# A change to a kernel

A Trainium2 kernel in raw Bass. Each change is traced through the code before it is run; then its result is given, and at the end why.

## The inputs

From the reference program:

~~~python
kernel_name = 'mk_adj_preln_d1_adj_256_28811c'
_drawn_inputs = setup_inputs
def setup_inputs(seed: int = 0):
    np.random.seed(seed)
    _w = jnp.asarray
    def _rec_inputs():
        import jax
        import jax.numpy as jnp
        _gk = jax.random.key(seed)
        x = -0.0005207 + 1.001 * jax.random.normal(jax.random.fold_in(_gk, 1), (8192, 256), jnp.float32)
        _w = (1.0 + jnp.arange(8192, dtype=jnp.float32)) ** -0.5
        _w = _w / _w.mean()
        _pij = jnp.clip(0.000488281 * _w[:, None] * _w[None, :], 0.0, 1.0)
        _a = jax.random.uniform(jax.random.fold_in(_gk, 2), (8192, 8192)) < _pij
        adj = _a.astype(jnp.int32)
        return x, adj
    x, adj = _rec_inputs()
    def _L0_gnn_setup():
        import jax, jax.numpy as jnp
        import numpy as np
        N, IN_DIM, OUT_DIM = (8192, 256, 256)
        NEG_INF = -1000000000.0
        key = jax.random.key(seed)
        k1, k2, k3, k4 = jax.random.split(key, 4)
        X = jax.random.normal(k1, (N, IN_DIM), dtype=jnp.float32)
        A = jax.random.randint(k2, (N, N), 0, 2).astype(jnp.int32)
        W_fc = jax.random.normal(k3, (IN_DIM, OUT_DIM), dtype=jnp.float32) * (1.0 / np.sqrt(IN_DIM))
        b_fc = jnp.zeros((OUT_DIM,), dtype=jnp.float32)
        w_att = jax.random.normal(k4, (2 * OUT_DIM,), dtype=jnp.float32) * (1.0 / np.sqrt(2 * OUT_DIM))
        b_att = jnp.zeros((), dtype=jnp.float32)
        return {'X': X, 'A': A, 'W_fc': W_fc, 'b_fc': b_fc, 'w_att': w_att, 'b_att': b_att}
    _L0_gnn_all = _L0_gnn_setup()
    _L0_gnn_in = {k: v for k, v in _L0_gnn_all.items() if k in ('W_fc', 'b_fc', 'w_att', 'b_att', )}
    del _L0_gnn_all
    return {
        "x": x,
        "adj": adj,
        "L0_gnn_W_fc": _L0_gnn_in["W_fc"],
        "L0_gnn_b_fc": _L0_gnn_in["b_fc"],
        "L0_gnn_w_att": _L0_gnn_in["w_att"],
        "L0_gnn_b_att": _L0_gnn_in["b_att"],
    }
def setup_inputs(seed=0):
    import zlib
    import numpy as np
    out = dict(_drawn_inputs(seed))
    spreads = {'L0_gnn_b_fc': (0.0, 0.1)}
    factors = {}
    for name, (base, spread) in spreads.items():
        noise = np.random.default_rng([zlib.crc32(name.encode()), seed]).standard_normal(out[name].shape)
        drawn = base * np.exp(spread * noise) if base else spread * noise
        out[name] = jnp.asarray(drawn.astype(out[name].dtype))
    for name, factor in factors.items():
        out[name] = (out[name] * factor).astype(out[name].dtype)
    return out
~~~

## The kernel

This version passes the check below. Parts that the changes do not touch are left out, as marked.

~~~python
from contextlib import ExitStack
import concourse.bass as bass
from concourse import mybir
ALU = mybir.AluOpType
ACT = mybir.ActivationFunctionType
AX = mybir.AxisListType
F32, F16, I32 = mybir.dt.float32, mybir.dt.float16, mybir.dt.int32
F8, BF16 = mybir.dt.float8e4, mybir.dt.bfloat16
P = 128
N = 8192
D = 256
NT = N // P
KH = D // P
LN_EPS = 1e-5
NV = D + 1
NE = D + 2
PITCH = 264
HIGH = PITCH
GT = 4
NG = NT // GT
DC = GT // 2
Q = 4
QP = P // Q
F = P // QP
CW = N // Q
PACK = 4
CWORDS = CW // PACK
PAIRS = NT // 2
QUARTER_ORDER = (0, 2, 1, 3)
RAW_TILES = 4
RAW = RAW_TILES * F
AHEAD = 6
# ... lines 33 to 40 stand in the diff
TOP = 32768.0
TINY = 1e-20
RSTD_STEPS = 5
EPI_STEPS = 7
NEG_INF = -1e9
MAX_SPREAD = 6.0
MAX_DEPTH = 1e8
MIN_G, MAX_G = 1e-12, 1e15
GEN_STEPS = 7
def build(nc, x, adj, w_fc, b_fc, w_att, b_att, scratch, out):
    with ExitStack() as ctx:
        def sb(name, shape, dt=F32):
            return ctx.enter_context(nc.sbuf_tensor(name, shape, dt))
        def sem(name):
            return ctx.enter_context(nc.semaphore(name))
        g_mem = sb("g_mem", [P, SHIFT + NT, PITCH])
        raw = sb("raw", [P, RAW, CW], BF16)
# ... lines 58 to 70 stand in the diff
        g_part = sb("g_part", [P, GT, D])
        ident = sb("ident", [P, P])
        ones_n = sb("ones_n", [P, P])
        eps = sb("eps", [P, 1])
        w_norm_sq = sb("w_norm_sq", [P, 1])
        w_norm = sb("w_norm", [P, 1])
        g_bound = sb("g_bound", [P, 1])
        inv_bound = sb("inv_bound", [P, 1])
# ... lines 79 to 85 stand in the diff
        direct = sb("direct", [P, 1], I32)
        neg_m = sb("neg_m", [P, 1])
        s_dst = sb("s_dst", [P, NT])
        e = sb("e", [P, NT])
        es = sb("es", [P, NT])
        den = sb("den", [P, 1])
        rden = sb("rden", [P, 1])
        lonely = sb("lonely", [P, 1])
        e_sums = sb("e_sums", [P, 2])
        late = sb("late", [P, 3 * GT, D])
        g_ext = g_mem[:, SHIFT:]
        slots = g_mem[:].rearrange("p t c -> p (t c)").bitcast(F16).rearrange("p (t c) -> p t c", c=2 * PITCH)
        low, high = slots[:, :, 0:D], slots[:, :, HIGH:HIGH + D]
        high_e = slots[:, :, HIGH:HIGH + D + 2]
# ... lines 100 to 108 stand in the diff
        base = late[:, 9]
        g_sum, g_mean = late[:, 10], late[:, 11]
        w_work = turned[:, RING - 1].rearrange("p t f b -> p (t f b)").bitcast(F32).rearrange("p (j k d) -> p j k d", j=4, k=KH)
        w_prod, w_sq = w_work[:, 0:2], w_work[:, 2]
        gen_adj = raw[:, 0:2 * F].rearrange("p f c -> p (f c)").bitcast(I32)
        gen_edge = gen_adj.bitcast(F32)
        gen_scores = raw[:, 2 * F:RAW].rearrange("p f c -> p (f c)").bitcast(F32)
        gen_blocks = gen_scores.rearrange("p (a t) -> p t a", t=NT)
        gen_s_dst = turned[:].rearrange("p h t f b -> p (h t f b)").bitcast(F32)
        gen_turned = y_t[:, :, 0:P]
        row_max, neg_row_max = den, lonely
        acc = ctx.enter_context(nc.psum_tensor("acc", [P, RING, 512], F32))
# ... lines 121 to 128 stand in the diff
        ident_ready = sem("ident_ready")
        consts = sem("consts")
        w_ready = sem("w_ready")
        w_sq_ready = sem("w_sq_ready")
        norms_psum = sem("norms_psum")
        norm_max = sem("norm_max")
        norm_root = sem("norm_root")
        bound_step = sem("bound_step")
        stats_done = sem("stats_done")
        var_ready = sem("var_ready")
        std_ready = sem("std_ready")
        rstd_step = sem("rstd_step")
        neg_mean_ready = sem("neg_mean_ready")
        y_dve = sem("y_dve")
        y_act = sem("y_act")
        yt_psum = sem("yt_psum")
        yt_ready = sem("yt_ready")
        g_psum = sem("g_psum")
        g_ready = sem("g_ready")
        part_sum = sem("part_sum")
        g_sum_ready = sem("g_sum_ready")
# ... lines 150 to 155 stand in the diff
        e_ready = sem("e_ready")
# ... lines 157 to 164 stand in the diff
        epi_step = sem("epi_step")
        out_ready = sem("out_ready")
        shift_step = sem("shift_step")
        check_step = sem("check_step")
        gen_setup = sem("gen_setup")
        gen_scratch = sem("gen_scratch")
        gen_s_dst_in = sem("gen_s_dst_in")
        gen_adj_in = sem("gen_adj_in")
        gen_x_in = sem("gen_x_in")
# ... lines 174 to 181 left out
        x_groups = x.rearrange("(p g n) d -> g p n d", p=P, n=GT)
        x_tiles = x.rearrange("(i p) d -> i p d", p=P)
        out_tiles = out.rearrange("(i p) d -> i p d", p=P)
        adj_quarters = adj.rearrange("(i f b) (q c) -> i q b f c", f=F, b=QP, q=Q)
# ... lines 186 to 188 left out
        def load_tile(i, slot):
            for q in QUARTER_ORDER:
                nc.gpsimd.dma_start(raw[q * QP:(q + 1) * QP, F * slot:F * (slot + 1)], adj_quarters[i, q]).then_inc(raw_in[slot], 16)
        def wait(eng, s, count):
            if not isinstance(count, int) or count > 0:
                eng.wait_ge(s, count)
        def is_direct(eng):
            eng.wait_ge(check_step, 6)
            return eng.value_load(direct[0:1, 0:1], min_val=0, max_val=1)
# ... lines 198 to 213 stand in the diff
            def store(i, slot):
                sp.wait_ge(out_ready, i + 1)
                sp.dma_start(out_tiles[i], y_out[:, slot]).then_inc(stored[slot], 16)
            def direct_rows():
                for i in range(RING):
                    load_residual(i, i)
                with sp.Fori(0, NT // RING - 1) as w:
                    for n in range(RING):
                        store(RING * w + n, n)
# ... lines 223 to 225 left out
                for slot in range(RING):
                    sp.wait_ge(stored[slot], 16 * (NT // RING))
            def general_rows():
                sp.wait_ge(s_dst_kept, 1)
                sp.dma_start(scratch.rearrange("(p t) -> p t", t=NT), s_dst[:]).then_inc(gen_scratch, 16)
                sp.wait_ge(gen_scratch, 16)
                sp.wait_ge(transposed, FIRST_ROWS * F)
                sp.dma_start(gen_s_dst, scratch.partition_broadcast(P)).then_inc(gen_s_dst_in, 16)
                for slot in range(RAW_TILES):
                    sp.wait_ge(raw_in[slot], 16 * Q * (1 + (slot < AHEAD - RAW_TILES)))
                def row_tile(w):
                    wait(sp, gen_step, GEN_STEPS * (w - 1) + 4)
                    sp.dma_start(gen_adj, adj_rows[w]).then_inc(gen_adj_in, 16)
                    wait(sp, gen_out, w)
                    sp.dma_start(x_res[:, 0], x_rows[w]).then_inc(gen_x_in, 16)
                    sp.wait_ge(gen_out, w + 1)
                    sp.dma_start(out_rows[w], y_out[:, 0]).then_inc(gen_stored, 16)
                row_tile(0)
                with sp.Fori(1, NT) as w:
                    row_tile(w)
                sp.wait_ge(gen_stored, 16 * NT)
            with sp.If(is_direct(sp) > 0):
                direct_rows()
            with sp.Else():
# ... lines 250 to 293 stand in the diff
                    for n in range(RAW_TILES):
                        next_tile(RAW_TILES * w + n, n)
        @block.tensor
# ... lines 297 to 324 stand in the diff
            pe.wait_ge(w_ready, 1)
            two_groups(0)
            pe.wait_ge(w_sq_ready, 1)
            pe.wait_ge(consts, 2)
            for k in range(KH):
                mm = nc.tensor.matmul(side_acc[:, 0, 0:D], ones_n[:], w_sq[:, k], start=(k == 0), stop=(k == KH - 1))
            mm.then_inc(norms_psum, 1)
# ... lines 332 to 337 stand in the diff
                    return nc.tensor.matmul(acc[:, bank, 0:D], turned_t, low[:, t], start=False, stop=False)
                def high_product():
                    return nc.tensor.matmul(acc[:, bank, 0:D + 2], turned_t, high_e[:, t], start=(t == 0), stop=(t == NT - 1))
                if t == 0:
                    high_product()
                    return low_product()
                low_product()
                return high_product()
# ... lines 346 to 354 stand in the diff
                        for t in range(first, end):
                            mm = products(row, row, t)
                        if end == NT:
                            mm.then_inc(summed, 1)
                    if end == NT - LAST_PIECE:
                        pe.wait_ge(g_sum_ready, 1)
                        nc.tensor.matmul(side_acc[:, 1, 0:D], ones_n[:], g_sum, start=True, stop=True).then_inc(g_mean_psum, 1)
                def row_tile(i, bank, slot):
                    pe.wait_ge(transposed, F * (i + 1))
                    wait(pe, out_ready, i - RING + 1)
                    pe.nop(nofuse=True)
                    for t in range(NT):
                        mm = products(bank, slot, t)
                    mm.then_inc(summed, 1)
                for i in range(FIRST_ROWS, RING):
                    row_tile(i, i, i)
                with pe.Fori(1, NT // RING) as w:
                    for n in range(RING):
                        row_tile(RING * w + n, n, n)
            def general_products():
                pe.wait_ge(g_ready, NT)
                pe.wait_ge(gen_setup, 2)
                def row_tile(w):
                    pe.wait_ge(gen_exp, w + 1)
                    wait(pe, gen_out, w)
                    for t in range(NT + 1):
                        if t < NT:
                            wait(pe, gen_turn_ready, NT * w + t - 1)
                            nc.tensor.transpose(turn_acc[:, t % 2, 0:P], gen_blocks[:, t], ident[:]).then_inc(gen_turn_psum, 1)
                        if t > 0:
                            pe.wait_ge(gen_turn_ready, NT * w + t)
                            nc.tensor.matmul(acc[:, 0, 0:NV], gen_turned[:, (t - 1) % 2], g_ext[:, t - 1, 0:NV],
                                             start=(t == 1), stop=(t == NT)).then_inc(gen_product, 1)
                row_tile(0)
                with pe.Fori(1, NT) as w:
                    row_tile(w)
            with pe.If(is_direct(pe) > 0):
                direct_products()
            with pe.Else():
                general_products()
        @block.scalar
# ... lines 396 to 435 stand in the diff
                    group(w, k)
            for k in range(2):
# ... lines 438 to 474 stand in the diff
                    nc.scalar.activation(gen_scores, gen_scores, ACT.Exp, bias=neg_row_max[:, 0:1]).then_inc(gen_exp, 1)
                    for t in range(NT):
                        act.wait_ge(gen_turn_psum, NT * w + t + 1)
                        wait(act, gen_product, NT * w + t - 1)
                        nc.scalar.activation(gen_turned[:, t % 2], turn_acc[:, t % 2, 0:P], ACT.Copy).then_inc(gen_turn_ready, 1)
                row_tile(0)
                with act.Fori(1, NT) as w:
                    row_tile(w)
            with act.If(is_direct(act) > 0):
                direct_parts()
            with act.Else():
                general_exponentials()
        @block.vector
# ... lines 488 to 501 stand in the diff
                    nc.vector.reciprocal(group_rstd, std[:, GT * g:GT * (g + 1)]).then_inc(rstd_step, 1)
# ... lines 503 to 540 stand in the diff
                                                              in1=wa_b[:, half * D:(half + 1) * D],
                                                              scale=1.0, scalar=0.0, op0=ALU.mult, op1=ALU.add,
                                                              accum_out=w_ext[:, k, D + j:D + j + 1])
                last.then_inc(w_ready, 1)
            def squares():
# ... lines 546 to 551 stand in the diff
                                                   accum_out=shift_terms[:, 1 + j:2 + j]).then_inc(shift_step, 1)
                dve.wait_ge(shift_step, 2)
                nc.vector.tensor_reduce(row_shift[:], shift_terms[:], AX.X, ALU.add).then_inc(shift_step, 1)
            def largest_norm():
                dve.wait_ge(norms_psum, 1)
                nc.vector.tensor_reduce(w_norm_sq[:], side_acc[:, 0, 0:D], AX.X, ALU.max).then_inc(norm_max, 1)
            def bound():
                dve.wait_ge(norm_root, 1)
                nc.vector.tensor_scalar(g_bound[:], w_norm[:], TINY, None, ALU.max).then_inc(bound_step, 1)
# ... lines 561 to 563 left out
                nc.vector.tensor_scalar(e_scale[:], inv_bound[:], TOP, None, ALU.mult).then_inc(bound_step, 1)
            def make_mask(i, f, slot, use):
                dve.wait_ge(raw_in[slot], 16 * Q * use)
                wait(dve, transposed, F * (i - 1) + f + 1)
                dve.nop(nofuse=True)
                nc.vector.tensor_scalar(mask[:, f], raw[:, F * slot + f], 0.0, None, ALU.is_gt, saturate=False).then_inc(masked, 1)
            def transpose_mask(i, slot, f):
                dve.wait_ge(masked, F * i + f + 1)
                wait(dve, summed, i - RING + 1)
                nc.vector.transpose(turned[:, slot, :, f], words[:, f]).then_inc(transposed, 1)
            def first_masks(j):
                i, f = j // (2 * F), j % F
                if j // F % 2 == 0:
# ... lines 577 to 606 stand in the diff
            nc.vector.tensor_scalar(spread, extremes_all[:, 0:1], extremes_all[:, 1:2], MAX_SPREAD, ALU.add, ALU.is_le).then_inc(check_step, 1)
            dve.wait_ge(bound_step, 3)
            dve.wait_ge(e_ready, 1)
            nc.vector.tensor_scalar(es[:], e[:], e_scale[:, 0:1], None, ALU.mult).then_inc(es_ready, 1)
            nc.vector.tensor_scalar(e_high, e[:], TOP, None, ALU.mult).then_inc(es_ready, 1)
            dve.wait_ge(es_ready, 2)
            nc.vector.scalar_tensor_tensor(e_low, e[:], TOP, e_high, ALU.mult, ALU.subtract).then_inc(es_ready, 1)
            dve.wait_ge(shift_step, 3)
            nc.vector.scalar_tensor_tensor(depth, extremes_all[:, 1:2], extremes_all[:, 2:3], row_shift[:],
                                           ALU.add, ALU.subtract).then_inc(check_step, 1)
# ... lines 617 to 621 left out
            nc.vector.tensor_reduce(direct[:], checks[:], AX.X, ALU.min).then_inc(check_step, 1)
            def low_part(t):
                dve.wait_ge(hi_ready, t + 1)
                nc.vector.scalar_tensor_tensor(low[:, t], g_ext[:, t, 0:D], es[:, bass.ds(t, 1)], high[:, t],
                                               ALU.mult, ALU.subtract).then_inc(lo_dve, 1)
            def epilogue(w, n):
                i = RING * w + n
                dve.wait_ge(x_res_in[n], 16 * (w + 1))
                nc.vector.tensor_tensor(shifted, x_res[:, n], b_all[:], ALU.add).then_inc(epi_step, 1)
                dve.wait_ge(summed, i + 1)
                nc.vector.tensor_copy(e_sums[:], acc[:, n, D:NE]).then_inc(epi_step, 1)
                dve.wait_ge(epi_step, EPI_STEPS * i + 2)
                nc.vector.tensor_scalar(lonely[:], e_sums[:, 0:1], 0.0, None, ALU.is_equal).then_inc(epi_step, 1)
                nc.vector.tensor_scalar(den[:], e_sums[:, 0:1], e_sums[:, 1:2], TINY, ALU.add, ALU.max).then_inc(epi_step, 1)
                dve.wait_ge(epi_step, EPI_STEPS * i + 4)
                nc.vector.tensor_scalar(den[:], den[:], inv_bound[:, 0:1], None, ALU.mult).then_inc(epi_step, 1)
                dve.wait_ge(epi_step, EPI_STEPS * i + 5)
                nc.vector.reciprocal(rden[:], den[:]).then_inc(epi_step, 1)
                nc.vector.scalar_tensor_tensor(base, g_mean, lonely[:, 0:1], shifted, ALU.mult, ALU.add).then_inc(epi_step, 1)
                dve.wait_ge(epi_step, EPI_STEPS * i + 7)
                wait(dve, stored[n], 16 * w)
                nc.vector.scalar_tensor_tensor(y_out[:, n], acc[:, n, 0:D], rden[:, 0:1], base,
                                               ALU.mult, ALU.add).then_inc(out_ready, 1)
            def ring(w):
                for n in range(RING):
                    i = RING * w + n
                    for f in range(F):
                        make_mask(i, f, n, w + 1)
                    epilogue(w - 1, n)
                    for f in range(F):
# ... lines 652 to 674 stand in the diff
                for n in range(RING):
# ... lines 676 to 683 stand in the diff
                def row_tile(w):
                    dve.wait_ge(gen_adj_in, 16 * (w + 1))
                    nc.vector.tensor_scalar(gen_edge, gen_adj, 0.0, None, ALU.is_gt).then_inc(gen_step, 1)
                    dve.wait_ge(gen_step, GEN_STEPS * w + 1)
                    wait(dve, gen_product, NT * w)
                    nc.vector.scalar_tensor_tensor(gen_scores, gen_s_dst, e[:, bass.ds(w, 1)], gen_edge,
                                                   ALU.add, ALU.mult).then_inc(gen_step, 1)
                    dve.wait_ge(gen_step, GEN_STEPS * w + 2)
                    nc.vector.tensor_scalar(gen_edge, gen_edge, 1.0, -NEG_INF, ALU.subtract, ALU.mult).then_inc(gen_step, 1)
                    dve.wait_ge(gen_step, GEN_STEPS * w + 3)
                    nc.vector.tensor_tensor(gen_scores, gen_scores, gen_edge, ALU.add).then_inc(gen_step, 1)
                    dve.wait_ge(gen_step, GEN_STEPS * w + 4)
                    nc.vector.tensor_reduce(row_max[:], gen_scores, AX.X, ALU.max).then_inc(gen_step, 1)
                    dve.wait_ge(gen_step, GEN_STEPS * w + 5)
                    nc.vector.tensor_scalar(neg_row_max[:], row_max[:], -1.0, None, ALU.mult).then_inc(gen_step, 1)
                    dve.wait_ge(gen_x_in, 16 * (w + 1))
                    nc.vector.tensor_tensor(shifted, x_res[:, 0], b_all[:], ALU.add).then_inc(gen_step, 1)
# ... lines 701 to 704 left out
                    wait(dve, gen_stored, 16 * w)
                    nc.vector.scalar_tensor_tensor(y_out[:, 0], acc[:, 0, 0:D], rden[:, 0:1], shifted,
                                                   ALU.mult, ALU.add).then_inc(gen_out, 1)
                row_tile(0)
                with dve.Fori(1, NT) as w:
# ... lines 710 to 715 left out
def kernel(**inputs):
# ... lines 717 to 727 left out
    args.append(nc.dram_tensor("scratch", (N,), F32, kind="Internal").ap())
    args.append(nc.dram_tensor("out", (N, D), F32, kind="ExternalOutput").ap())
# ... lines 730 to 732 left out
~~~

## The check

Each version is built for the chip and then run in the instruction-level simulator with its race detector on. The run must end, and the outputs must be finite and agree with the reference within bounds. A version can fail by a data race, a semaphore race, a deadlock, NaN or inf, wrong values, a read of memory that it has not written, or a refusal by the build. The simulator fills memory that was never written with NaN and refuses most reads of bytes that still belong to an earlier tile.

## Change 1, to the kernel above

~~~diff
--- before.py
+++ after.py
@@ -33,8 +33,9 @@
 RING = 4
 UNROLL = 8
 FIRST_ROWS = 3
-POOL_PART = 2
-DVE_PARTS = [0, 1, 3]
+PAIRS_G = GT // 2
+STATS_AFTER = {0: (1,), 1: (2,), 2: (3,), 3: (4, 5), 4: (6,), 5: (7, 8), 6: (9,), 7: (10,), 9: (11,), 11: (12,), 12: (13,), 13: (14,), 14: (15,)}
+EARLY_STEPS = [0] * 7 + [2, 3, 2, 3, 1, 1, 1, 1, 3]
 LAST_PIECE = 12
 PIECES = [(0, 2), (2, 4)] + [(t, t + 4) for t in range(4, NT - LAST_PIECE, 4)] + [(NT - LAST_PIECE, NT)]
 SHIFT = 8
@@ -58,13 +59,13 @@
         mask = sb("mask", [P, F, CW], F8)
         turned = sb("turned", [P, RING, CWORDS // QP, F, QP], I32)
         stats = sb("stats", [P, GT, 6])
-        mean_var = sb("mean_var", [P, 2, GT, 2])
-        neg_mean = sb("neg_mean", [P, 2, GT - DC])
+        mean_var = sb("mean_var", [P, NG, GT, 2])
+        neg_mean = sb("neg_mean", [P, NG, GT - DC])
         std = sb("std", [P, NT])
         rstd = sb("rstd", [P, NT])
         var_eps = sb("var_eps", [P, GT])
         newton = sb("newton", [P, GT])
-        y_t = sb("y_t", [P, 2, NE])
+        y_t = sb("y_t", [P, 2, 2 * D])
         w_ext = sb("w_ext", [P, KH, NE])
         wa_b = sb("wa_b", [P, 2 * D])
         b_all = sb("b_all", [P, D])
@@ -79,7 +80,8 @@
         e_scale = sb("e_scale", [P, 1])
         extremes = sb("extremes", [P, 3])
         least = sb("least", [P, 2])
-        extremes_all = sb("extremes_all", [P, 3])
+        max_row = sb("max_row", [3, 1])
+        max_diag = sb("max_diag", [3, 3])
         shift_terms = sb("shift_terms", [P, 3])
         row_shift = sb("row_shift", [P, 1])
         checks = sb("checks", [P, 4])
@@ -100,9 +102,6 @@
         e_high, e_low = slots[:, 0:NT, HIGH + D], slots[:, 0:NT, HIGH + D + 1]
         words = mask[:].rearrange("p f c -> p (f c)").bitcast(I32).rearrange("p (f a t) -> p f t a", f=F, a=QP)
         at = turned[:].rearrange("p h t f b -> p (h t f b)").bitcast(F8).rearrange("p (h t m r) -> p h t m r", h=RING, m=P, r=PACK)
-        x_in = [g_mem[:, GT * k:GT * (k + 1)].rearrange("p t c -> p (t c)")[:, 0:GT * D].rearrange("p (n d) -> p n d", n=GT)
-                for k in range(2)]
-        scaled = y_t[:, :, 0:D]
         y = late[:, 0:2 * GT].rearrange("p (k n) d -> p k n d", k=2)
         x_res, y_out = late[:, 0:RING], late[:, RING:2 * RING]
         shifted = late[:, 8]
@@ -121,8 +120,11 @@
         turn_acc = ctx.enter_context(nc.psum_tensor("turn_acc", [P, 2, 512], F32))
         side_acc = ctx.enter_context(nc.psum_tensor("side_acc", [P, 2, 512], F32))
         g_acc = acc
+        extremes_all = side_acc[:, 1, D:D + 3]
         weights_in = sem("weights_in")
-        x_in_s = [[sem(f"x_in_{k}_{who}") for who in ("dve", "act")] for k in range(2)]
+        biases_in = sem("biases_in")
+        x_in = [sem(f"x_in_{g}") for g in range(NG)]
+        x_first_in = sem("x_first_in")
         raw_in = [sem(f"raw_in_{k}") for k in range(RAW_TILES)]
         x_res_in = [sem(f"x_res_in_{k}") for k in range(RING)]
         stored = [sem(f"stored_{k}") for k in range(RING)]
@@ -150,6 +152,8 @@
         g_mean_psum = sem("g_mean_psum")
         g_mean_ready = sem("g_mean_ready")
         extremes_ready = sem("extremes_ready")
+        extremes_turned = sem("extremes_turned")
+        max_step = sem("max_step")
         extremes_all_ready = sem("extremes_all_ready")
         neg_m_ready = sem("neg_m_ready")
         s_dst_kept = sem("s_dst_kept")
@@ -157,8 +161,6 @@
         es_ready = sem("es_ready")
         hi_ready = sem("hi_ready")
         lo_dve = sem("lo_dve")
-        scaled_ready = sem("scaled_ready")
-        lo_pool = sem("lo_pool")
         masked = sem("masked")
         transposed = sem("transposed")
         summed = sem("summed")
@@ -198,16 +200,10 @@
         block = ctx.enter_context(nc.Block())
         @block.sync
         def _(sp):
-            def load_x(w):
-                for k in range(2):
-                    wait(sp, y_dve, DC * (2 * w + k - 1))
-                    sp.dma_start(x_in[k][:, 0:DC], x_groups[2 * w + k][:, 0:DC]).then_inc(x_in_s[k][0], 16)
-                    wait(sp, y_act, (GT - DC) * (2 * w + k - 1))
-                    sp.dma_start(x_in[k][:, DC:GT], x_groups[2 * w + k][:, DC:GT]).then_inc(x_in_s[k][1], 16)
-            for w in range(2):
-                load_x(w)
-            with sp.Fori(2, NG // 2) as w:
-                load_x(w)
+            sp.dma_start(g_ext[:, 0:DC, 0:D], x_groups[0][:, 0:DC]).then_inc(x_first_in, 16)
+            sp.dma_start(g_ext[:, DC:GT, 0:D], x_groups[0][:, DC:GT]).then_inc(x_in[0], 16)
+            for g in range(1, NG):
+                sp.dma_start(g_ext[:, GT * g:GT * (g + 1), 0:D], x_groups[g]).then_inc(x_in[g], 16)
             def load_residual(i, slot):
                 wait(sp, out_ready, i - RING + 1)
                 sp.dma_start(x_res[:, slot], x_tiles[i]).then_inc(x_res_in[slot], 16)
@@ -250,44 +246,37 @@
                 general_rows()
         @block.gpsimd
         def _(pool):
-            for i in range(RAW_TILES):
-                load_tile(i, i)
             nc.gpsimd.memset(ident[:], 0.0).then_inc(ident_ready, 1)
             pool.wait_ge(ident_ready, 1)
             nc.gpsimd.affine_select(out=ident[:], in_=ident[:], compare_op=ALU.not_equal, fill=1.0, base=0,
                                     pattern=[[-1, P]], channel_multiplier=1).then_inc(ident_ready, 1)
+            pool.wait_ge(x_in[NG - 1], 16)
+            for i in range(RAW_TILES):
+                load_tile(i, i)
             pool.wait_ge(g_ready, GT)
             nc.gpsimd.tensor_copy(g_part[:], g_ext[:, 0:GT, 0:D]).then_inc(part_sum, 1)
             def add_group(g):
                 pool.wait_ge(g_ready, GT * (g + 1))
                 pool.wait_ge(part_sum, g)
                 nc.gpsimd.tensor_tensor(g_part[:], g_part[:], g_ext[:, bass.ds(g * GT, GT), 0:D], ALU.add).then_inc(part_sum, 1)
-            with pool.Fori(1, NG - 1) as g:
+            with pool.Fori(1, 7) as g:
                 add_group(g)
-            pool.wait_ge(extremes_ready, 3)
-            nc.gpsimd.partition_all_reduce(extremes_all[:], extremes[:], P, bass.bass_isa.ReduceOp.max).then_inc(extremes_all_ready, 1)
-            add_group(NG - 1)
-            def low_parts(w):
-                for half in range(2):
-                    g = 2 * w + half
-                    t = 4 * g + POOL_PART
-                    pool.wait_ge(hi_ready, t + 1)
-                    wait(pool, lo_pool, g - 1)
-                    nc.gpsimd.tensor_tensor(scaled[:, half], g_ext[:, t, 0:D], es[:, bass.ds(t, 1)].to_broadcast([P, D]),
-                                            ALU.mult).then_inc(scaled_ready, 1)
-                    pool.wait_ge(scaled_ready, g + 1)
-                    nc.gpsimd.tensor_tensor(low[:, t], scaled[:, half], high[:, t],
-                                            ALU.subtract).then_inc(lo_pool, 1)
-            low_parts(0)
-            for i in range(RAW_TILES, AHEAD):
-                pool.wait_ge(masked, F * (i - RAW_TILES + 1))
-                load_tile(i, i % RAW_TILES)
+            pool.wait_ge(masked, F)
+            load_tile(RAW_TILES, 0)
+            with pool.Fori(7, 12) as g:
+                add_group(g)
+            pool.wait_ge(masked, 2 * F)
+            load_tile(RAW_TILES + 1, 1)
+            with pool.Fori(12, NG) as g:
+                add_group(g)
+            pool.wait_ge(part_sum, NG)
+            nc.gpsimd.tensor_tensor(g_part[:, 0:2], g_part[:, 0:2], g_part[:, 2:4], ALU.add).then_inc(part_sum, 1)
+            pool.wait_ge(part_sum, NG + 1)
+            nc.gpsimd.tensor_tensor(g_sum, g_part[:, 0], g_part[:, 1], ALU.add).then_inc(g_sum_ready, 1)
             def next_tile(i, slot):
                 pool.wait_ge(masked, F * (i - RAW_TILES + 1))
                 load_tile(i, slot)
             with pool.If(is_direct(pool) > 0):
-                with pool.Fori(1, NT // UNROLL) as w:
-                    low_parts(w)
                 for i in range(AHEAD, 2 * RAW_TILES):
                     next_tile(i, i % RAW_TILES)
                 with pool.Fori(2, NT // RAW_TILES) as w:
@@ -297,28 +286,31 @@
         def _(pe):
             pe.wait_ge(ident_ready, 2)
             def turn(w, m):
-                t = 2 * GT * w + m
-                g, n = 2 * w + m // GT, m % GT
-                if n < DC:
-                    pe.wait_ge(y_dve, DC * g + n + 1)
+                q = 2 * PAIRS_G * w + m
+                g, k = 2 * w + m // PAIRS_G, m // PAIRS_G % 2
+                if m % PAIRS_G == 0:
+                    pe.wait_ge(y_dve, DC * (g + 1))
                 else:
-                    pe.wait_ge(y_act, (GT - DC) * g + n - DC + 1)
-                wait(pe, yt_ready, t - 1)
-                for k in range(KH):
-                    mm = nc.tensor.transpose(turn_acc[:, m % 2, k * P:(k + 1) * P],
-                                             y[:, m // GT % 2, m % GT, k * P:(k + 1) * P], ident[:])
+                    pe.wait_ge(y_act, (GT - DC) * (g + 1))
+                wait(pe, yt_ready, q - 1)
+                for n in range(2):
+                    for h in range(KH):
+                        mm = nc.tensor.transpose(turn_acc[:, m % 2, n * D + h * P:n * D + (h + 1) * P],
+                                                 y[:, k, m % PAIRS_G * 2 + n, h * P:(h + 1) * P], ident[:])
                 mm.then_inc(yt_psum, 1)
             def times_w(w, m):
-                t = 2 * GT * w + m
-                pe.wait_ge(yt_ready, t + 1)
-                wait(pe, g_ready, t - GT + 1)
-                for k in range(KH):
-                    mm = nc.tensor.matmul(g_acc[:, m % GT, 0:NE], y_t[:, m % 2, k * P:(k + 1) * P], w_ext[:, k],
-                                          start=(k == 0), stop=(k == KH - 1))
-                mm.then_inc(g_psum, 1)
+                q = 2 * PAIRS_G * w + m
+                pe.wait_ge(yt_ready, q + 1)
+                for n in range(2):
+                    t = 2 * q + n
+                    wait(pe, g_ready, t - GT + 1)
+                    for h in range(KH):
+                        mm = nc.tensor.matmul(g_acc[:, (2 * m + n) % GT, 0:NE], y_t[:, m % 2, n * D + h * P:n * D + (h + 1) * P], w_ext[:, h],
+                                              start=(h == 0), stop=(h == KH - 1))
+                    mm.then_inc(g_psum, 1)
             def two_groups(w, last=False):
-                for m in range(2 * GT):
-                    if not (last and m == 2 * GT - 1):
+                for m in range(2 * PAIRS_G):
+                    if not (last and m == 2 * PAIRS_G - 1):
                         turn(w, m + 1)
                     times_w(w, m)
             turn(0, 0)
@@ -332,6 +324,10 @@
             with pe.Fori(1, NG // 2 - 1) as w:
                 two_groups(w)
             two_groups(NG // 2 - 1, last=True)
+            pe.wait_ge(extremes_ready, 3)
+            nc.tensor.transpose(side_acc[0:3, 0, 0:P], extremes[:], ident[:]).then_inc(extremes_turned, 1)
+            pe.wait_ge(max_step, 2)
+            nc.tensor.matmul(extremes_all, ones_n[0:3, :], max_diag[:], start=True, stop=True).then_inc(extremes_all_ready, 1)
             def products(bank, slot, t):
                 turned_t = at[:, slot, t // PACK, :, t % PACK]
                 def low_product():
@@ -346,9 +342,7 @@
             def direct_products():
                 pe.wait_ge(es_ready, 3)
                 for first, end in PIECES:
-                    from_pool = sum(t % 4 == POOL_PART for t in range(end))
-                    pe.wait_ge(lo_dve, end - from_pool)
-                    wait(pe, lo_pool, from_pool)
+                    pe.wait_ge(lo_dve, end)
                     for row in range(FIRST_ROWS):
                         if first == 0:
                             pe.wait_ge(transposed, F * (row + 1))
@@ -396,40 +390,48 @@
         def _(act):
             act.dma_start(w_ext[:, :, 0:D], w_fc.rearrange("(k p) d -> p k d", p=P)).then_inc(weights_in, 16)
             act.dma_start(wa_b[:], w_att.partition_broadcast(P)).then_inc(weights_in, 16)
-            act.dma_start(b_all[:], b_fc.partition_broadcast(P)).then_inc(weights_in, 16)
-            act.dma_start(shift_terms[:, 0:1], b_att.partition_broadcast(P)).then_inc(weights_in, 16)
+            act.dma_start(b_all[:], b_fc.partition_broadcast(P)).then_inc(biases_in, 16)
+            act.dma_start(shift_terms[:, 0:1], b_att.partition_broadcast(P)).then_inc(biases_in, 16)
             act.wait_ge(consts, 2)
-            def deviation(w, k):
-                g = 2 * w + k
+            def deviation(g):
                 act.wait_ge(var_ready, GT * (g + 1))
-                nc.scalar.activation(std[:, bass.ds(GT * g, GT)], mean_var[:, k, :, 1], ACT.Sqrt, bias=eps[:, 0:1]).then_inc(std_ready, 1)
-            def centre(w, k, n):
-                g = 2 * w + k
+                nc.scalar.activation(std[:, bass.ds(GT * g, GT)], mean_var[:, bass.ds(g, 1), :, 1], ACT.Sqrt, bias=eps[:, 0:1]).then_inc(std_ready, 1)
+            def centre(g, k, n):
                 act.wait_ge(neg_mean_ready, g + 1)
-                wait(act, yt_psum, GT * (g - 1))
-                nc.scalar.activation(y[:, k, n], x_in[k][:, n], ACT.Relu, bias=neg_mean[:, k, n - DC:n - DC + 1]).then_inc(y_act, 1)
-            def turned_y(t, slot):
-                act.wait_ge(yt_psum, t + 1)
-                wait(act, g_psum, t - 1)
-                nc.scalar.activation(y_t[:, slot, 0:D], turn_acc[:, slot, 0:D], ACT.Copy).then_inc(yt_ready, 1)
+                wait(act, yt_psum, PAIRS_G * (g - 1))
+                nc.scalar.activation(y[:, k, n], g_ext[:, bass.ds(GT * g + n, 1), 0:D], ACT.Relu,
+                                     bias=neg_mean[:, bass.ds(g, 1), n - DC:n - DC + 1]).then_inc(y_act, 1)
+            def turned_y(q, slot):
+                act.wait_ge(yt_psum, q + 1)
+                wait(act, g_psum, 2 * (q - 1))
+                nc.scalar.activation(y_t[:, slot], turn_acc[:, slot], ACT.Copy).then_inc(yt_ready, 1)
             def scaled_g(g, n):
                 act.wait_ge(g_psum, GT * g + n + 1)
                 act.wait_ge(rstd_step, RSTD_STEPS * (g + 1))
                 nc.scalar.activation(g_ext[:, GT * g + n, 0:NE], g_acc[:, n, 0:NE], ACT.Copy, scale=rstd[:, bass.ds(GT * g + n, 1)]).then_inc(g_ready, 1)
             def group(w, k, last=False):
                 g = 2 * w + k
-                for n in range(GT):
-                    turned_y(GT * g + n, n % 2)
-                    if not isinstance(g, int) or g > 0:
-                        scaled_g(g - 1, n)
-                    if n == 0 and not last:
-                        deviation(w + k, 1 - k)
-                    if 1 <= n <= GT - DC and not last:
-                        centre(w + k, 1 - k, DC + n - 1)
-            deviation(0, 0)
-            for n in range(DC, GT):
-                centre(0, 0, n)
-            group(0, 0)
+                turned_y(PAIRS_G * g, 0)
+                scaled_g(g - 1, 2)
+                scaled_g(g - 1, 3)
+                if not last:
+                    centre(g + 1, 1 - k, 2)
+                    deviation(g + 1)
+                turned_y(PAIRS_G * g + 1, 1)
+                scaled_g(g, 0)
+                scaled_g(g, 1)
+                if not last:
+                    centre(g + 1, 1 - k, 3)
+            deviation(0)
+            centre(0, 0, 2)
+            centre(0, 0, 3)
+            turned_y(0, 0)
+            turned_y(1, 1)
+            deviation(1)
+            centre(1, 1, 2)
+            centre(1, 1, 3)
+            scaled_g(0, 0)
+            scaled_g(0, 1)
             group(0, 1)
             with act.Fori(1, 3) as w:
                 for k in range(2):
@@ -438,37 +440,30 @@
                 group(3, k)
             act.wait_ge(norm_max, 1)
             nc.scalar.activation(w_norm[:], w_norm_sq[:], ACT.Sqrt, scale=float(D * N)).then_inc(norm_root, 1)
-            with act.Fori(4, 6) as w:
-                for k in range(2):
-                    group(w, k)
-            with act.Fori(6, NG // 2 - 1) as w:
+            with act.Fori(4, NG // 2 - 1) as w:
                 for k in range(2):
                     group(w, k)
             group(NG // 2 - 1, 0)
             group(NG // 2 - 1, 1, last=True)
-            for n in range(GT):
+            for n in range(2, GT):
                 scaled_g(NG - 1, n)
             act.preload_act_table(ACT.Exp)
             act.wait_ge(neg_m_ready, 1)
             nc.scalar.activation(e[:], g_ext[:, :, D], ACT.Exp, bias=neg_m[:, 0:1]).then_inc(e_ready, 1)
             def high_part(w, n):
                 t = UNROLL * w + n
-                before = UNROLL // 4 * w + (n - SHIFT) // 4
-                if n % 4 == POOL_PART:
-                    wait(act, lo_pool, before + 1)
-                else:
-                    wait(act, lo_dve, 3 * before + DVE_PARTS.index(n % 4) + 1)
+                wait(act, lo_dve, t - SHIFT + 1)
                 nc.scalar.activation(high[:, t], g_ext[:, t, 0:D], ACT.Copy, scale=es[:, bass.ds(t, 1)]).then_inc(hi_ready, 1)
             act.wait_ge(es_ready, 1)
             for n in range(SHIFT):
                 high_part(0, n)
             def direct_parts():
-                with act.Fori(1, NT // UNROLL - 1) as w:
+                with act.Fori(1, NT // UNROLL) as w:
+                    act.wait_ge(part_sum, 2 * w)
                     for n in range(UNROLL):
                         high_part(w, n)
-                act.wait_ge(part_sum, NG)
-                for n in range(UNROLL):
-                    high_part(NT // UNROLL - 1, n)
+                act.wait_ge(g_mean_psum, 1)
+                nc.scalar.activation(g_mean, side_acc[:, 1, 0:D], ACT.Copy).then_inc(g_mean_ready, 1)
             def general_exponentials():
                 def row_tile(w):
                     act.wait_ge(gen_step, GEN_STEPS * w + 6)
@@ -488,14 +483,11 @@
         def _(dve):
             nc.vector.memset(ones_n[:], 1.0 / N).then_inc(consts, 1)
             nc.vector.memset(eps[:], LN_EPS).then_inc(consts, 1)
-            def statistics(g, k, n):
-                nc.vector.bn_stats(stats[:, n], x_in[k][:, n]).then_inc(stats_done, 1)
-            def aggregate(k, n):
-                nc.vector.bn_aggr(mean_var[:, k, n], stats[:, n]).then_inc(var_ready, 1)
-            def centre(k, n):
-                nc.vector.tensor_scalar(y[:, k, n], x_in[k][:, n], mean_var[:, k, n, 0:1], 0.0,
-                                        ALU.subtract, ALU.max).then_inc(y_dve, 1)
-            def newton_step(g, k, step):
+            def statistics(g, n):
+                nc.vector.bn_stats(stats[:, n], g_ext[:, GT * g + n, 0:D]).then_inc(stats_done, 1)
+            def aggregate(g, n):
+                nc.vector.bn_aggr(mean_var[:, g, n], stats[:, n]).then_inc(var_ready, 1)
+            def newton_step(g, step):
                 group_rstd = rstd[:, GT * g:GT * (g + 1)]
                 if step == 0:
                     dve.wait_ge(std_ready, g + 1)
@@ -503,38 +495,38 @@
                 if step == 1:
                     dve.wait_ge(rstd_step, RSTD_STEPS * g + 1)
                     nc.vector.tensor_tensor(newton[:], group_rstd, group_rstd, ALU.mult).then_inc(rstd_step, 1)
-                    nc.vector.tensor_scalar(var_eps[:], mean_var[:, k, :, 1], LN_EPS, None, ALU.add).then_inc(rstd_step, 1)
+                    nc.vector.tensor_scalar(var_eps[:], mean_var[:, g, :, 1], LN_EPS, None, ALU.add).then_inc(rstd_step, 1)
                 if step == 2:
                     dve.wait_ge(rstd_step, RSTD_STEPS * g + 3)
                     nc.vector.scalar_tensor_tensor(newton[:], newton[:], -0.5, var_eps[:], ALU.mult, ALU.mult).then_inc(rstd_step, 1)
                 if step == 3:
                     dve.wait_ge(rstd_step, RSTD_STEPS * g + 4)
                     nc.vector.scalar_tensor_tensor(group_rstd, newton[:], 1.5, group_rstd, ALU.add, ALU.mult).then_inc(rstd_step, 1)
-            def group(w, k, meanwhile=None):
-                g = 2 * w + k
-                before = not isinstance(g, int) or g > 0
+            def group_statistics(g):
+                if g == 0:
+                    dve.wait_ge(x_first_in, 16)
+                else:
+                    dve.wait_ge(x_in[g], 16)
                 for n in range(GT + 1):
-                    if n == 0:
-                        dve.wait_ge(x_in_s[k][0], 16 * (w + 1))
-                    if n == DC:
-                        dve.wait_ge(x_in_s[k][1], 16 * (w + 1))
+                    if g == 0 and n == DC:
+                        dve.wait_ge(x_in[0], 16)
                     if n < GT:
-                        statistics(g, k, n)
-                        if before:
-                            newton_step(g - 1, 1 - k, n)
+                        statistics(g, n)
+                        if g > 0:
+                            newton_step(g - 1, n)
                     if n > 0:
                         dve.wait_ge(stats_done, GT * g + n)
-                        aggregate(k, n - 1)
+                        aggregate(g, n - 1)
                 dve.wait_ge(var_ready, GT * (g + 1))
-                wait(dve, y_act, (GT - DC) * (g - 1))
-                nc.vector.tensor_scalar(neg_mean[:, k], mean_var[:, k, DC:GT, 0], -1.0, None, ALU.mult).then_inc(neg_mean_ready, 1)
-                if meanwhile is not None:
-                    first_masks(meanwhile)
-                wait(dve, yt_psum, GT * (g - 1))
+                nc.vector.tensor_scalar(neg_mean[:, g], mean_var[:, g, DC:GT, 0], -1.0, None, ALU.mult).then_inc(neg_mean_ready, 1)
+            def centre(g):
+                dve.wait_ge(var_ready, GT * (g + 1))
+                wait(dve, yt_psum, PAIRS_G * (g - 1))
                 for n in range(DC):
-                    centre(k, n)
+                    nc.vector.tensor_scalar(y[:, g % 2, n], g_ext[:, GT * g + n, 0:D], mean_var[:, g, n, 0:1], 0.0,
+                                            ALU.subtract, ALU.max).then_inc(y_dve, 1)
             def weights():
-                dve.wait_ge(weights_in, 64)
+                dve.wait_ge(weights_in, 32)
                 for j, half in ((0, 1), (1, 0)):
                     for k in range(KH):
                         last = nc.vector.tensor_tensor_reduce(out=w_prod[:, j, k], in0=w_ext[:, k, 0:D],
@@ -546,6 +538,7 @@
                 nc.vector.tensor_tensor(w_sq, w_ext[:, :, 0:D], w_ext[:, :, 0:D], ALU.mult).then_inc(w_sq_ready, 1)
             def shift():
                 dve.wait_ge(w_ready, 1)
+                dve.wait_ge(biases_in, 32)
                 for j in range(2):
                     nc.vector.tensor_tensor_reduce(out=w_prod[:, j, 0], in0=b_all[:], in1=wa_b[:, j * D:(j + 1) * D],
                                                    scale=1.0, scalar=0.0, op0=ALU.mult, op1=ALU.add,
@@ -577,30 +570,39 @@
                     make_mask(i, f, i, 1)
                 else:
                     transpose_mask(i, i, f)
-            group(0, 0)
+            group_statistics(0)
+            centre(0)
             weights()
-            group(0, 1)
+            group_statistics(1)
+            centre(1)
             squares()
             shift()
-            for j in range(2, NG):
-                group(j // 2, j % 2, meanwhile=j - 2)
-                if j == 4:
+            group_statistics(2)
+            done = 0
+            for g in range(2, NG):
+                centre(g)
+                for ahead in STATS_AFTER.get(g, ()):
+                    group_statistics(ahead)
+                if g == 4:
                     largest_norm()
-                if j == 10:
+                if g == 8:
                     bound()
-            for step in range(GT):
-                newton_step(NG - 1, 1, step)
-            for j in range(NG - 2, 4 * F):
-                first_masks(j)
+                for j in range(done, done + EARLY_STEPS[g]):
+                    first_masks(j)
+                done += EARLY_STEPS[g]
+                if g == NG - 2:
+                    for step in range(GT):
+                        newton_step(NG - 1, step)
             dve.wait_ge(g_ready, NT)
             nc.vector.tensor_reduce(extremes[:, 0:1], g_ext[:, :, D], AX.X, ALU.max).then_inc(extremes_ready, 1)
             nc.vector.tensor_reduce(least[:], g_ext[:, :, D:NE].rearrange("p t c -> p c t"), AX.X, ALU.min).then_inc(extremes_ready, 1)
             dve.wait_ge(extremes_ready, 2)
             nc.vector.tensor_scalar(extremes[:, 1:3], least[:], -1.0, None, ALU.mult).then_inc(extremes_ready, 1)
             nc.vector.tensor_copy(s_dst[:], g_ext[:, :, D]).then_inc(s_dst_kept, 1)
-            for f in range(F):
-                make_mask(2, f, 2, 1)
-            transpose_mask(2, 2, 0)
+            dve.wait_ge(extremes_turned, 1)
+            nc.vector.tensor_reduce(max_row[:], side_acc[0:3, 0, 0:P], AX.X, ALU.max).then_inc(max_step, 1)
+            dve.wait_ge(max_step, 1)
+            nc.vector.tensor_scalar(max_diag[:], ident[0:3, 0:3], max_row[:, 0:1], float(N), ALU.mult, ALU.mult).then_inc(max_step, 1)
             dve.wait_ge(extremes_all_ready, 1)
             nc.vector.tensor_scalar(neg_m[:], extremes_all[:, 0:1], -1.0, None, ALU.mult).then_inc(neg_m_ready, 1)
             spread, depth = checks[:, 0:1], checks[:, 1:2]
@@ -652,23 +654,18 @@
                         transpose_mask(i, n, f)
             def low_parts(w):
                 for n in range(UNROLL):
-                    if n % 4 != POOL_PART:
-                        low_part(UNROLL * w + n)
+                    low_part(UNROLL * w + n)
             low_parts(0)
-            for f in range(1, F):
-                transpose_mask(2, 2, f)
+            for j in range(done, FIRST_ROWS * 2 * F):
+                first_masks(j)
             def direct_rows():
                 for f in range(F):
                     with dve.Fori(max(1, f * NT // UNROLL // F), (f + 1) * NT // UNROLL // F) as w:
                         low_parts(w)
-                    if f == 0:
-                        dve.wait_ge(part_sum, NG)
-                        nc.vector.tensor_reduce(g_sum, g_part[:].rearrange("p n d -> p d n"), AX.X, ALU.add).then_inc(g_sum_ready, 1)
                     make_mask(3, f, 3, 1)
-                dve.wait_ge(g_mean_psum, 1)
-                nc.vector.tensor_copy(g_mean, side_acc[:, 1, 0:D]).then_inc(g_mean_ready, 1)
                 for f in range(F):
                     transpose_mask(3, 3, f)
+                dve.wait_ge(g_mean_ready, 1)
                 ring(1)
                 with dve.Fori(2, NT // RING) as w:
                     ring(w)
@@ -676,8 +673,7 @@
                     epilogue(NT // RING - 1, n)
             def general_rows():
                 nc.vector.tensor_scalar(e[:], g_ext[:, :, D + 1], row_shift[:, 0:1], None, ALU.add).then_inc(gen_setup, 1)
-                dve.wait_ge(lo_dve, SHIFT // 4 * 3)
-                dve.wait_ge(lo_pool, SHIFT // 4)
+                dve.wait_ge(lo_dve, SHIFT)
                 nc.vector.memset(g_ext[:, :, D], 1.0).then_inc(gen_setup, 1)
                 dve.wait_ge(gen_setup, 2)
                 dve.wait_ge(gen_s_dst_in, 16)
~~~

### Trace

1. The hunks in order.
- Constants: `PAIRS_G` = 2, `STATS_AFTER` and `EARLY_STEPS` replace the Pool/DVE split of the low parts.
- SBUF: `mean_var` and `neg_mean` hold all 16 groups; `y_t` is [P,2,512]; `max_row` and `max_diag` are new; `extremes_all` moves to PSUM, `side_acc` bank 1, columns 256..258.
- Semaphores: one `x_in[g]` per group, plus `x_first_in`, `biases_in`, `extremes_turned`, `max_step`; the scaled and Pool-low semaphores go.
- Sync: x lands directly in `g_ext[..., 0:D]`, with no ring waits.
- Pool: tile loads after `x_in[15]`, group adds, tree sum into `g_sum`; no low parts.
- PE: turns and products in pairs of tiles; transpose and matmul replace the all-reduce.
- ACT: `group` reordered; `high_part` waits on `lo_dve` and `part_sum`; it copies `g_mean`.
- DVE: statistics split from centring, run ahead by `STATS_AFTER`; mask steps spread by `EARLY_STEPS`; all low parts.

2. Space, in bytes per partition: g_mem 76032, raw 65536, mask 8192, turned 32768, late 12288, g_part 4096, y_t 4096, w_ext 2064, wa_b 2048, b_all 1024, ident and ones_n 1024, five [P,64] tensors 1280, stats 96, mean_var 512, neg_mean 128. These make 211184. The printed small tensors add 156, giving 211340, or about 211856 if each takes 32. The Trainium skill puts the usable space at about 208 KiB, 212992. It fits on the printed tensors.

3. Does `scaled_g` overwrite x in `g_ext` too early? `scaled_g(g, n)` waits `g_psum`, behind `yt_ready`, `yt_psum`, then `y_dve`/`y_act`, which the centring increments after reading x. Statistics precede centring through `var_ready`. Each tile's x is dead by then.

4. Pair buffers. Turn q uses `turn_acc` bank q%2, last read by `turned_y(q-2)`; `wait(pe, yt_ready, q - 1)` covers it. Two tiles of 256 fp32 columns fill exactly 512, one bank. `turned_y(q)` waits `g_psum` 2(q-1), covering the two tiles of pair q-2. `y[:, g%2]` is rewritten after `yt_psum` 2(g-1), so pair 2g-3, the last of group g-2, has been turned.

5. The extremes. `transpose(side_acc[0:3, 0, 0:P], extremes[:], ident[:])` gives 3 rows of 128. `max_diag` = ident × max × 8192; ones of 1/8192 over K=3 give each maximum on all partitions. DVE then takes one PSUM tensor input plus a PSUM pointer scalar, and the Trainium skill's PSUM page says pointer scalars do not count toward the one-PSUM-input limit. Could the `g_mean` matmul into bank 1 collide with those reads? PE first passes `eng.wait_ge(check_step, 6)` in `is_direct`, after spread and depth. No collision there.

6. `high_part(w, n)` writes over `g_ext` t-8. For w=1 that is groups 0 and 1, needing `part_sum` 2 = 2w; for w=7, groups 12 and 13, needing 14. Both `act.wait_ge(part_sum, 2 * w)` and the `lo_dve` wait at t-7 hold.

7. The DVE/ACT/PE loop, as programmed. DVE runs statistics 0, centre 0, weights, statistics 1, centre 1, statistics 2, then for g from 2: `centre(g)` and the statistics of `STATS_AFTER[g]`. `group_statistics(g)` contains `newton_step(g - 1, n)`, whose step 0 is `dve.wait_ge(std_ready, g + 1)` with that g-1 as its g. So statistics of group s waits `std_ready` s, which means `deviation(s-1)`.

ACT issues `deviation(g + 1)` inside group g, after `turned_y(PAIRS_G * g, 0)`. So `deviation(s-1)` stands in group s-2, behind turn 2(s-2). Turn 2(s-2) is the even pair of group s-2 and waits `y_dve, DC * (g + 1)`, so it needs DVE `centre(s-2)`. Statistics s may therefore stand no earlier than after `centre(s-2)`.

8. First trips against that rule.
- s=1 and s=2: `deviation(0)` precedes everything, and `deviation(1)` comes before `group(0, 1)`, behind turns 0 and 1 only. Both need centre 0, which is issued.
- After centre 2: statistics 3 needs centre 1. Satisfied.
- After centre 3: statistics 4 needs centre 2; statistics 5 needs centre 3. Satisfied, with no slack left for 5: ACT group 3 passes `turned_y(6)` on `y_dve` 8, centre 4 on `neg_mean_ready` 5, then issues `deviation(4)`.
- After centre 4: statistics 6 needs centre 4. Satisfied.

9. g=5: `STATS_AFTER[5]` is (7, 8). Statistics 7 needs `std_ready` 7, `deviation(6)`, in ACT group 5 behind turn 10, which needs `y_dve` 12. Centres 0 to 5 give exactly 12. It passes.

Statistics 8 issues `statistics(8, 0)`, then `newton_step(7, 0)`: `dve.wait_ge(std_ready, 8)`. Only `deviation(7)` makes that eighth increment. It stands in ACT `group(3, 0)`, g=6, whose first act is `turned_y(12, 0)`, waiting `yt_psum` 13. Turn q=12 is `turn(2, 4)`: g = 2·2 + 4//2 = 6, m even, so `pe.wait_ge(y_dve, 14)`. `y_dve` stands at 12; 13 and 14 come from `centre(6)`, which DVE issues at g=6, after the statistics it is stopped in.

10. Can anything break this ring? ACT could reach `deviation(7)` earlier only if it stood in front of `turned_y(12)`; the printed `group` puts it after `turned_y` and `scaled_g`. The calls outside `group` are `deviation(0)` and `deviation(1)` only. `y_dve` is incremented only in DVE's `centre`. DVE's and ACT's queues are strict FIFO, and PE's waits hold its queue, so no reordering helps. The ring DVE → ACT → PE → DVE is closed on every schedule.

11. Remaining places. Pool's `pool.wait_ge(masked, F)` and its `x_in[15]` wait depend on DVE or on independent loads and cannot feed the ring. Low parts: `lo_dve` now counts every tile, and `pe.wait_ge(lo_dve, end)` agrees. `bass.ds(g, 1)` slices keep a size-1 dimension in ACT inputs; the element counts match, and whether the builder minds the extra dimension is not stated.

12. Weighing. The circular wait at `newton_step(7, 0)` is certain and depends on no timing; the extra dimension at the build is only a small doubt. No race or wrong read was found ahead of it. The forecast is that the kernel stops with DVE on `std_ready` 8, ACT on `yt_psum` 13 and PE on `y_dve` 14.

Verdict before the run: it deadlocks (chance of passing: 4 in 100).

### Result

The version deadlocked.

~~~text
DeadlockException: Deadlock detected!
simulate(): machine quiescent with 17 timeline(s) still parked — deadlock:
  core 0 I-259: parked on SemWait { wait: SyncWait { sync_type: semaphore, id: 149, ant_name: Some("g_ready"), wait_mode: sem_ge_reg, wait_value: None, wait_reg: Some("Pool_tmp_256") }, receive_overhead_ns: 8 }
  core 0 I-2807: parked on SemWait { wait: SyncWait { sync_type: semaphore, id: 146, ant_name: Some("yt_psum"), wait_mode: sem_ge_imm, wait_value: Some(13), wait_reg: None }, receive_overhead_ns: 4 }
  core 0 I-4213: parked on SemWait { wait: SyncWait { sync_type: semaphore, id: 141, ant_name: Some("std_ready"), wait_mode: sem_ge_imm, wait_value: Some(8), wait_reg: None }, receive_overhead_ns: 7 }
[cut]
~~~

## Trying a fix

Step 9 found it: DVE's `std_ready` 8 is `newton_step(7, 0)`, ACT's `yt_psum` 13 is turn 12. Step 7's rule, statistics s after `centre(s-2)`, also breaks for 9 after centre 6 and 10 after centre 7. The table must delay 8, 9 and 10 by one group.

~~~diff
--- before.py
+++ after.py
@@ -35,5 +35,5 @@
 FIRST_ROWS = 3
 PAIRS_G = GT // 2
-STATS_AFTER = {0: (1,), 1: (2,), 2: (3,), 3: (4, 5), 4: (6,), 5: (7, 8), 6: (9,), 7: (10,), 9: (11,), 11: (12,), 12: (13,), 13: (14,), 14: (15,)}
+STATS_AFTER = {0: (1,), 1: (2,), 2: (3,), 3: (4, 5), 4: (6,), 5: (7,), 6: (8,), 7: (9,), 8: (10,), 9: (11,), 11: (12,), 12: (13,), 13: (14,), 14: (15,)}
 EARLY_STEPS = [0] * 7 + [2, 3, 2, 3, 1, 1, 1, 1, 3]
 LAST_PIECE = 12
~~~

Every statistics s from 3 to 15 now follows `centre(s-2)` and precedes `centre(s)`, so each `deviation(s-1)` can be reached; `bound()` at g=8 needs only statistics 8 and centre 7. Order and totals of the increments stay the same, and no space is added. The risk is a race or wrong value in the later extremes, low parts or epilogue, which the deadlock kept from running; no such fault shows in the printed lines. Chance of passing: 88 in 100.

The patched version passed the check.

The run confirms that moving statistics 8, 9 and 10 one centre later ends the deadlock; it was not made on a chip. No single table entry was tested alone. The patch cures the fault and gives up only part of the lead of those three.

"must delay" is too strong: taking `newton_step(g - 1, n)` out of the run-ahead statistics could serve too. "needs only" omits `norm_max`. "Order" holds within each semaphore, not between `stats_done` and `y_dve`.

## Why change 1 failed

The rule is in the code: a wait must not stand ahead, on its own queue, of work its increment needs. Before the change, `group` centred its tiles before the next group's statistics and Newton steps began, so ACT's next `deviation` was always reachable. A chip would hang too: the cycle is of semaphore waits on in-order queues, on every schedule; not run there.

The trace in hindsight. The forecast before the run of change 1 was right. Step 9 decided it, resting on the ordering rule of step 7; its `y_dve` 14 is not in the part of the message that is shown.

Step 2 is false in one sum: "The printed small tensors add 156"; they add 152, so the total is 211336, not 211340. The padded figure of 211856 (21 tensors at 32 bytes) stands, and so does the fit.

The result settles the doubt of step 11 about the size-1 dimension from `bass.ds(g, 1)`: the build accepted it and the simulation ran, and the patched version leaves those operands as they are. The legality of the new extremes path in step 5 is supported by the patched version, which leaves it as it is and passes.

To carry over. When a change lets one engine run a stage ahead by a table, take each table entry and follow every wait inside the run-ahead call to the increment that meets it. Check that the other engines can reach that increment without work the first engine issues later.
